# First version of a four-layer residual graph-attention stack (8-head GAT, GELU layer, two ELU layers) in direct Bass, with hand-written semaphores across all engines

A Trainium2 kernel in raw Bass, reviewed for correctness before it was run.

## The reference

~~~python
import numpy as np
import jax
import jax.numpy as jnp
def _softmax(x, axis=-1):
    return jax.nn.softmax(x, axis=axis)
def _gelu(x):
    return jax.nn.gelu(x, approximate=True)
def _silu(x):
    return jax.nn.silu(x)
def _sigmoid(x):
    return jax.nn.sigmoid(x)
def _layernorm(x, axis=-1, eps=1e-05):
    m = jnp.mean(x, axis=axis, keepdims=True)
    v = jnp.var(x, axis=axis, keepdims=True)
    return (x - m) / jnp.sqrt(v + eps)
def _scatter_add(tgt, idx, src, axis=0):
    return tgt.at[idx].add(src)
def _segment_sum(src, seg, n):
    return jax.ops.segment_sum(src, seg, n)
kernel_name = 'mk_adj_preln_d4_adj_r2_61ffff'
def setup_inputs(seed: int=0):
    np.random.seed(seed)
    _w = jnp.asarray
    def _rec_inputs():
        import jax
        import jax.numpy as jnp
        _gk = jax.random.key(seed)
        x = -0.000929 + 1 * jax.random.normal(jax.random.fold_in(_gk, 1), (2048, 128), jnp.float32)
        _a = jax.random.bernoulli(jax.random.fold_in(_gk, 2), 0.0078125, (2048, 2048))
        adj = _a.astype(jnp.int32)
        return (x, adj)
    x, adj = _rec_inputs()
    def _L0_gnn_setup():
        import jax, jax.numpy as jnp
        import numpy as np
        N, F_IN, NHID, NHEADS, OUTDIM = (2048, 128, 128, 8, 128)
        ALPHA = 0.2
        NEG = -9000000000000000.0
        def _gat(x, adj, W_heads, a1, a2, W_out, b_out):
            Wh = jnp.einsum('nf,hfd->hnd', x, W_heads)
            s1 = jnp.einsum('hnd,hd->hn', Wh, a1)
            s2 = jnp.einsum('hnd,hd->hn', Wh, a2)
            e = s1[:, :, None] + s2[:, None, :]
            e = jnp.where(e > 0, e, ALPHA * e)
            e = jnp.where(adj[None, :, :] > 0, e, NEG)
            att = jax.nn.softmax(e, axis=-1)
            hp = jnp.einsum('hnm,hmd->hnd', att, Wh)
            hp = jax.nn.elu(hp)
            feat = jnp.transpose(hp, (1, 0, 2)).reshape(N, NHEADS * NHID)
            return feat @ W_out + b_out
        key = jax.random.key(seed)
        ks = jax.random.split(key, 7)
        x = jax.random.normal(ks[0], (N, F_IN), jnp.float32)
        adj = jax.random.randint(ks[1], (N, N), 0, 2, jnp.int32)
        W_heads = jax.random.normal(ks[2], (NHEADS, F_IN, NHID), jnp.float32) * (1.414 / np.sqrt(F_IN))
        a1 = jax.random.normal(ks[3], (NHEADS, NHID), jnp.float32) * 0.1
        a2 = jax.random.normal(ks[4], (NHEADS, NHID), jnp.float32) * 0.1
        W_out = jax.random.normal(ks[5], (NHID * NHEADS, OUTDIM), jnp.float32) * (1.0 / np.sqrt(NHID * NHEADS))
        b_out = jnp.zeros((OUTDIM,), jnp.float32)
        return {'x': x, 'adj': adj, 'W_heads': W_heads, 'a1': a1, 'a2': a2, 'W_out': W_out, 'b_out': b_out}
    _L0_gnn_all = _L0_gnn_setup()
    _L0_gnn_in = {k: v for k, v in _L0_gnn_all.items() if k in ('W_heads', 'a1', 'a2', 'W_out', 'b_out')}
    del _L0_gnn_all
    def _L1_gnn_setup():
        import jax, jax.numpy as jnp
        import numpy as np
        N_NODES = 4096
        IN_F = 128
        OUT_F = 128
        ALPHA = 0.2
        key = jax.random.key(seed)
        k1, k2, k3, k4 = jax.random.split(key, 4)
        X = jax.random.normal(k1, (N_NODES, IN_F), dtype=jnp.float32)
        A = jax.random.randint(k2, (N_NODES, N_NODES), 0, 2, dtype=jnp.int32)
        W = jax.random.normal(k3, (OUT_F, IN_F), dtype=jnp.float32) * (1.0 / np.sqrt(IN_F))
        r = jax.random.normal(k4, (2 * OUT_F, 1), dtype=jnp.float32)
        return {'X': X, 'A': A, 'W': W, 'r': r}
    _L1_gnn_all = _L1_gnn_setup()
    _L1_gnn_in = {k: v for k, v in _L1_gnn_all.items() if k in ('W', 'r')}
    del _L1_gnn_all
    def _L2_gnn_setup():
        import jax, jax.numpy as jnp
        import numpy as np
        N = 4096
        IN_F = 128
        OUT_F = 128
        ALPHA = 0.2
        NEG_INF = -1000000000000.0
        def _xavier(key, shape, gain=1.414):
            fan_in, fan_out = (shape[0], shape[1])
            bound = gain * np.sqrt(6.0 / (fan_in + fan_out))
            return jax.random.uniform(key, shape, jnp.float32, -bound, bound)
        key = jax.random.key(seed)
        k1, k2, k3, k4 = jax.random.split(key, 4)
        inp = jax.random.normal(k1, (N, IN_F), jnp.float32)
        adj = jax.random.randint(k2, (N, N), 0, 2, jnp.int32)
        W = _xavier(k3, (IN_F, OUT_F))
        a = _xavier(k4, (2 * OUT_F, 1))
        return {'inp': inp, 'adj': adj, 'W': W, 'a': a}
    _L2_gnn_all = _L2_gnn_setup()
    _L2_gnn_in = {k: v for k, v in _L2_gnn_all.items() if k in ('W', 'a')}
    del _L2_gnn_all
    def _L3_gnn_setup():
        import jax, jax.numpy as jnp
        import numpy as np
        ALPHA = 0.2
        NEG_INF = -9000000000000000.0
        key = jax.random.key(seed)
        k1, k2, k3, k4 = jax.random.split(key, 4)
        N, F_in, F_out = (4096, 128, 128)
        x = jax.random.normal(k1, (N, F_in), dtype=jnp.float32)
        adj = jax.random.randint(k2, (N, N), 0, 2, dtype=jnp.int32)
        W = jax.random.normal(k3, (F_in, F_out), dtype=jnp.float32) * (1.0 / np.sqrt(F_in))
        a = jax.random.normal(k4, (2 * F_out, 1), dtype=jnp.float32) * 0.05
        return {'x': x, 'adj': adj, 'W': W, 'a': a}
    _L3_gnn_all = _L3_gnn_setup()
    _L3_gnn_in = {k: v for k, v in _L3_gnn_all.items() if k in ('W', 'a')}
    del _L3_gnn_all
    return {'x': x, 'adj': adj, 'L0_gnn_W_heads': _L0_gnn_in['W_heads'], 'L0_gnn_a1': _L0_gnn_in['a1'], 'L0_gnn_a2': _L0_gnn_in['a2'], 'L0_gnn_W_out': _L0_gnn_in['W_out'], 'L0_gnn_b_out': _L0_gnn_in['b_out'], 'L1_gnn_W': _L1_gnn_in['W'], 'L1_gnn_r': _L1_gnn_in['r'], 'L2_gnn_W': _L2_gnn_in['W'], 'L2_gnn_a': _L2_gnn_in['a'], 'L3_gnn_W': _L3_gnn_in['W'], 'L3_gnn_a': _L3_gnn_in['a']}
def reference(x, adj, L0_gnn_W_heads, L0_gnn_a1, L0_gnn_a2, L0_gnn_W_out, L0_gnn_b_out, L1_gnn_W, L1_gnn_r, L2_gnn_W, L2_gnn_a, L3_gnn_W, L3_gnn_a):
    import jax
    import jax.numpy as jnp
    def _L0_gnn_ref(x, adj, W_heads, a1, a2, W_out, b_out):
        import jax, jax.numpy as jnp
        import numpy as np
        N, F_IN, NHID, NHEADS, OUTDIM = (2048, 128, 128, 8, 128)
        ALPHA = 0.2
        NEG = -9000000000000000.0
        def _gat(x, adj, W_heads, a1, a2, W_out, b_out):
            Wh = jnp.einsum('nf,hfd->hnd', x, W_heads)
            s1 = jnp.einsum('hnd,hd->hn', Wh, a1)
            s2 = jnp.einsum('hnd,hd->hn', Wh, a2)
            e = s1[:, :, None] + s2[:, None, :]
            e = jnp.where(e > 0, e, ALPHA * e)
            e = jnp.where(adj[None, :, :] > 0, e, NEG)
            att = jax.nn.softmax(e, axis=-1)
            hp = jnp.einsum('hnm,hmd->hnd', att, Wh)
            hp = jax.nn.elu(hp)
            feat = jnp.transpose(hp, (1, 0, 2)).reshape(N, NHEADS * NHID)
            return feat @ W_out + b_out
        return _gat(x, adj, W_heads, a1, a2, W_out, b_out)
    def _L1_gnn_ref(X, A, W, r):
        import jax, jax.numpy as jnp
        import numpy as np
        N_NODES = 4096
        IN_F = 128
        OUT_F = 128
        ALPHA = 0.2
        Wh = X @ W.T
        F_out = Wh.shape[-1]
        r_src = r[:F_out, 0]
        r_dst = r[F_out:, 0]
        s_i = Wh @ r_src
        s_j = Wh @ r_dst
        e = s_i[:, None] + s_j[None, :]
        e = jnp.where(e >= 0, e, ALPHA * e)
        e = jnp.where(A == 0, -jnp.inf, e)
        attention = jax.nn.softmax(e, axis=1)
        output = attention @ Wh
        return jax.nn.gelu(output, approximate=False)
    def _L2_gnn_ref(inp, adj, W, a):
        import jax, jax.numpy as jnp
        import numpy as np
        N = 4096
        IN_F = 128
        OUT_F = 128
        ALPHA = 0.2
        NEG_INF = -1000000000000.0
        def _xavier(key, shape, gain=1.414):
            fan_in, fan_out = (shape[0], shape[1])
            bound = gain * np.sqrt(6.0 / (fan_in + fan_out))
            return jax.random.uniform(key, shape, jnp.float32, -bound, bound)
        h = inp @ W
        a1 = a[:OUT_F, 0]
        a2 = a[OUT_F:, 0]
        s1 = h @ a1
        s2 = h @ a2
        e = jax.nn.leaky_relu(s1[:, None] + s2[None, :], negative_slope=ALPHA)
        att = jnp.where(adj > 0, e, NEG_INF)
        att = jax.nn.softmax(att, axis=1)
        h_prime = att @ h
        return jax.nn.elu(h_prime)
    def _L3_gnn_ref(x, adj, W, a):
        import jax, jax.numpy as jnp
        import numpy as np
        ALPHA = 0.2
        NEG_INF = -9000000000000000.0
        h = x @ W
        F_out = h.shape[1]
        a1 = a[:F_out, 0]
        a2 = a[F_out:, 0]
        s1 = h @ a1
        s2 = h @ a2
        e = jax.nn.leaky_relu(s1[:, None] + s2[None, :], negative_slope=ALPHA)
        scores = jnp.where(adj > 0, e, NEG_INF)
        attention = jax.nn.softmax(scores, axis=1)
        h_prime = attention @ h
        return jax.nn.elu(h_prime)
    h = jnp.maximum(_layernorm(x, axis=-1), 0.0)
    x = x + _L0_gnn_ref(h, adj, L0_gnn_W_heads, L0_gnn_a1, L0_gnn_a2, L0_gnn_W_out, L0_gnn_b_out)
    h = jnp.maximum(_layernorm(x, axis=-1), 0.0)
    x = x + _L1_gnn_ref(h, adj, L1_gnn_W, L1_gnn_r)
    h = jnp.maximum(_layernorm(x, axis=-1), 0.0)
    x = x + _L2_gnn_ref(h, adj, L2_gnn_W, L2_gnn_a)
    h = jnp.maximum(_layernorm(x, axis=-1), 0.0)
    x = x + _L3_gnn_ref(h, adj, L3_gnn_W, L3_gnn_a)
    return x
_drawn_inputs = setup_inputs
def setup_inputs(seed=0):
    import zlib
    import numpy as np
    out = dict(_drawn_inputs(seed))
    spreads = {'L0_gnn_b_out': (0.0, 0.1)}
    factors = {'L3_gnn_a': 3.9}
    for name, (base, spread) in spreads.items():
        noise = np.random.default_rng([zlib.crc32(name.encode()), seed]).standard_normal(out[name].shape)
        drawn = base * np.exp(spread * noise) if base else spread * noise
        out[name] = jnp.asarray(drawn.astype(out[name].dtype))
    for name, factor in factors.items():
        out[name] = (out[name] * factor).astype(out[name].dtype)
    return out
~~~

## The kernel

A first version; none has passed the check yet.

The kernel runs four pre-norm attention layers with x, V and a bf16 transposed adjacency mask resident in SBUF. Leaky-ReLU softmax weights are factored as v·max(rho, t), so one VectorE instruction per source tile makes 128×1024 masked weights. TensorE multiplies them by V, which carries the denominator in a 129th column. Heads run in hardware loops over two destination halves, and the previous half's normalisation, ELU and output projection are slipped into the current half. For the eight heads, rho rows go through DRAM and are broadcast back to all partitions, one half at a time.

~~~python
import concourse.bass as bass
from concourse import mybir
from contextlib import ExitStack
def gat_stack(nc, x, adj_t, w0, a1, a2, w_out, b_out, w1_t, r1, w2, av2, w3, av3, out):
    fp32, bf16, i32 = mybir.dt.float32, mybir.dt.bfloat16, mybir.dt.int32
    ALU, ACT, AX = mybir.AluOpType, mybir.ActivationFunctionType, mybir.AxisListType
    N, D = x.shape
    H = w0.shape[0]
    P = 128
    NT = N // P
    CH = N // 2
    NK = CH // P
    VW = D + 1
    RING = 4
    PER_BANK = 512 // VW
    NB = -(-NK // PER_BANK)
    STAGE = 4
    ALPHA, EPS = 0.2, 1e-5
    U1, U2 = 2 * H, 2 * H + 2
    ctx = ExitStack()
    with ctx:
        def sb(name, shape, dt=fp32):
            return ctx.enter_context(nc.sbuf_tensor(name, shape, dt))
        def sem(name):
            return ctx.enter_context(nc.semaphore(name))
        adjT = sb("adjT", [P, NT, N], bf16)
        stage = sb("stage", [P, STAGE, CH], i32)
        probs = sb("probs", [P, RING, CH])
        rho = sb("rho", [P, N])
        rho_rows = sb("rho_rows", [H, N])
        V = sb("V", [P, NT, VW])
        X = sb("X", [P, NT, D])
        hT = sb("hT", [P, N])
        rows = sb("rows", [P, 2, NK, D])
        hpT = sb("hpT", [P, NK, P])
        W0 = sb("W0", [P, H, D])
        Wout = sb("Wout", [P, H, D])
        WL = sb("WL", [P, 3, D])
        a_rep = sb("a_rep", [P, 2, H * D])
        al_rep = sb("al_rep", [P, 3, 2, D])
        wa0 = sb("wa0", [P, 2, H])
        waL = sb("waL", [P, 3, 2])
        wa_now = sb("wa_now", [P, 2])
        bias_rep = sb("bias_rep", [P, D])
        mean_w = sb("mean_w", [P, H * D])
        ident = sb("ident", [P, P])
        stats = sb("stats", [P, NK, 6])
        mv = sb("mv", [P, NK, 2])
        nwt = sb("nwt", [P, 4, NK])
        seed = sb("seed", [P, NK], i32)
        hsum = sb("hsum", [P, 4])
        hmean = sb("hmean", [P, 2])
        cmax = sb("cmax", [P, H])
        c_row = sb("c_row", [H, 1])
        c_rep = sb("c_rep", [P, H])
        d_all = sb("d_all", [P, H, NT])
        t_all = sb("t_all", [P, H, NT])
        v_all = sb("v_all", [P, H, NT])
        t_now = sb("t_now", [P, NT])
        v_now = sb("v_now", [P, NT])
        den = sb("den", [P, 4, NK])
        rho_dram = nc.dram_tensor("rho_dram", (H, N), fp32, kind="Internal").ap()
        acc = ctx.enter_context(nc.psum_tensor("acc", [P, 2, NB, 512], fp32))
        side = ctx.enter_context(nc.psum_tensor("side", [P, 2, 512], fp32))
        score_bank = acc[:, 1, 2, :]
        s1_banks = [acc[:, 1, 0, :], acc[:, 1, 1, :], side[:, 0, :], side[:, 1, :]]
        x_in = sem("x_in")
        w_in = sem("w_in")
        adj_in = [sem(f"adj_in{s}") for s in range(STAGE)]
        ident_zero = sem("ident_zero")
        ident_ready = sem("ident_ready")
        adj_ready = sem("adj_ready")
        wa_ready = sem("wa_ready")
        dve_step = sem("dve_step")
        act_step = sem("act_step")
        norm_ready = sem("norm_ready")
        h_ready = sem("h_ready")
        hT_psum = sem("hT_psum")
        hT_ready = sem("hT_ready")
        s2_psum = sem("s2_psum")
        cmax_ready = sem("cmax_ready")
        cmaxT_psum = sem("cmaxT_psum")
        c_row_ready = sem("c_row_ready")
        c_psum = sem("c_psum")
        d_ready = sem("d_ready")
        tv_ready = sem("tv_ready")
        s1_psum = sem("s1_psum")
        r_ready = sem("r_ready")
        rho_ready = sem("rho_ready")
        rho_stored = sem("rho_stored")
        rho_in = sem("rho_in")
        hmean_ready = sem("hmean_ready")
        meanw_psum = sem("meanw_psum")
        meanw_ready = sem("meanw_ready")
        wh_psum = sem("wh_psum")
        v_ready = sem("v_ready")
        probs_ready = sem("probs_ready")
        summed = sem("summed")
        rden_ready = sem("rden_ready")
        rows_copied = sem("rows_copied")
        rows_fixed = sem("rows_fixed")
        act_ready = sem("act_ready")
        elu_ready = sem("elu_ready")
        hpT_psum = sem("hpT_psum")
        hpT_ready = sem("hpT_ready")
        proj_psum = sem("proj_psum")
        x_added = sem("x_added")
        out_done = sem("out_done")
        block = ctx.enter_context(nc.Block())
        x_v = x.rearrange("(t p) d -> p t d", p=P)
        out_v = out.rearrange("(t p) d -> p t d", p=P)
        def group(c, k):
            return acc[:, c, k // PER_BANK, (k % PER_BANK) * VW:(k % PER_BANK) * VW + VW]
        @block.sync
        def _(sp):
            for c in range(2):
                sp.dma_start(X[:, c * NK:(c + 1) * NK, :], x_v[:, c * NK:(c + 1) * NK, :]).then_inc(x_in, 16)
            sp.dma_start(W0[:, :, :], w0.rearrange("h f d -> f h d")).then_inc(w_in, 16)
            sp.dma_start(Wout[:, :, :], w_out.rearrange("(h d) o -> d h o", h=H)).then_inc(w_in, 16)
            for l, w in enumerate((w1_t, w2, w3)):
                sp.dma_start(WL[:, l, :], w).then_inc(w_in, 16)
            for s, a in enumerate((a1, a2)):
                sp.dma_start(a_rep[:, s, :], a.rearrange("(o h) d -> o (h d)", o=1).to_broadcast([P, H * D])).then_inc(w_in, 16)
            for l, a in enumerate((r1, av2, av3)):
                sp.dma_start(al_rep[:, l, :, :].rearrange("p s d -> p (s d)"),
                             a.rearrange("k o -> o k").to_broadcast([P, 2 * D])).then_inc(w_in, 16)
            sp.dma_start(bias_rep[:, :], b_out.rearrange("(o d) -> o d", o=1).to_broadcast([P, D])).then_inc(w_in, 16)
            for n in range(2 * NT):
                c, j = n // NT, n % NT
                if n >= STAGE:
                    sp.wait_ge(adj_ready, n - STAGE + 1)
                sp.dma_start(stage[:, n % STAGE, :], adj_t[j * P:(j + 1) * P, c * CH:(c + 1) * CH]).then_inc(adj_in[n % STAGE], 16)
        @block.gpsimd
        def _(pool):
            nc.gpsimd.memset(ident[:, :], 0.0).then_inc(ident_zero, 1)
            pool.wait_ge(ident_zero, 1)
            nc.gpsimd.affine_select(out=ident[:, :], in_=ident[:, :], compare_op=ALU.not_equal, fill=1.0,
                                    base=0, pattern=[[-1, P]], channel_multiplier=1).then_inc(ident_ready, 1)
            for n in range(2 * NT):
                c, j = n // NT, n % NT
                pool.wait_ge(adj_in[n % STAGE], 16 * (n // STAGE + 1))
                nc.gpsimd.tensor_scalar(adjT[:, j, c * CH:(c + 1) * CH], stage[:, n % STAGE, :], 1.0, 0.0,
                                        ALU.min, ALU.max).then_inc(adj_ready, 1)
            pool.wait_ge(rho_ready, 4)
            pool.dma_start(rho_dram[:, :], rho_rows[:, :]).then_inc(rho_stored, 16)
            pool.wait_ge(rho_stored, 16)
            def load_rho(h, c):
                pool.dma_start(rho[:, c * CH:(c + 1) * CH],
                               rho_dram[bass.ds(h, 1), c * CH:(c + 1) * CH].to_broadcast([P, CH])).then_inc(rho_in, 16)
            load_rho(0, 0)
            load_rho(0, 1)
            with pool.Fori(0, H - 1) as h:
                for c in range(2):
                    pool.wait_ge(probs_ready, h * (2 * NT) + (c + 1) * NT)
                    load_rho(h + 1, c)
        @block.tensor
        def _(pe):
            def prologue(n, heads, wa_s1, wa_s2, w_cols, mean):
                if heads > 1:
                    pe.wait_ge(ident_ready, 1)
                for r in range(4):
                    c = r // 2
                    pe.wait_ge(h_ready, n * 2 + c + 1)
                    if r >= 2:
                        pe.wait_ge(hT_ready, n * 4 + r - 1)
                    for k in range(4):
                        last = nc.tensor.transpose(side[:, r % 2, k * P:(k + 1) * P],
                                                   rows[:, c, (r % 2) * 4 + k, :], ident[:, :])
                    last.then_inc(hT_psum, 1)
                pe.wait_ge(hT_ready, n * 4 + 4)
                pe.wait_ge(wa_ready, n + 1)
                for j in range(NT):
                    last = nc.tensor.matmul(score_bank[:, j * heads:(j + 1) * heads], hT[:, j * P:(j + 1) * P],
                                            wa_s2, start=True, stop=True)
                last.then_inc(s2_psum, 1)
                for k in range(4):
                    last = nc.tensor.matmul(s1_banks[k][0:wa_s1.shape[1], :], wa_s1, hT[:, k * 512:(k + 1) * 512],
                                            start=True, stop=True)
                    last.then_inc(s1_psum, 1)
                pe.wait_ge(cmax_ready, n + 1)
                nc.tensor.transpose(score_bank[0:heads, 256:256 + P], cmax[:, 0:heads], ident[:, :]).then_inc(cmaxT_psum, 1)
                pe.wait_ge(c_row_ready, n + 1)
                nc.tensor.matmul(score_bank[:, 384:384 + heads], c_row[0:heads, 0:1].to_broadcast([heads, P]),
                                 ident[0:heads, 0:heads], start=True, stop=True).then_inc(c_psum, 1)
                if mean:
                    pe.wait_ge(hmean_ready, n + 1)
                    pe.wait_ge(r_ready, n * 4 + 4)
                    for k in range(-(-heads * D // 512)):
                        cols = min(512, heads * D)
                        last = nc.tensor.matmul(s1_banks[k][:, 0:cols], hmean[:, 1:2].to_broadcast([P, P]),
                                                w_cols[:, k * cols:(k + 1) * cols], start=True, stop=True)
                    last.then_inc(meanw_psum, 1)
            def project(q, w, before):
                for g in range(4):
                    if g < 2:
                        before()
                    else:
                        pe.wait_ge(v_ready, q * 4 + g - 1)
                    for k in range(4):
                        j = 4 * g + k
                        last = nc.tensor.matmul(side[:, g % 2, k * D:(k + 1) * D], hT[:, j * P:(j + 1) * P], w,
                                                start=True, stop=True)
                    last.then_inc(wh_psum, 1)
            def unit(u, c, q, aside=None):
                for j in range(NT):
                    if j == 0 and not (isinstance(u, int) and u < 2):
                        pe.wait_ge(rows_copied, u - 1)
                    if c == 0 and j % 4 == 0:
                        pe.wait_ge(v_ready, q * 4 + j // 4 + 1)
                    pe.wait_ge(probs_ready, u * NT + j + 1)
                    for k in range(NK):
                        last = nc.tensor.matmul(group(c, k), probs[:, j % RING, k * P:(k + 1) * P], V[:, j, :],
                                                start=(j == 0 and k % PER_BANK == 0), stop=(j == NT - 1),
                                                skip_group_check=True)
                    last.then_inc(summed, 1)
                    if aside is not None and j == 8:
                        pe.wait_ge(v_ready, q * 4 + 4)
                        transpose_rows(u - 1)
                    if aside is not None and j == 11:
                        out_projection(u - 1, aside)
            def transpose_rows(u):
                pe.wait_ge(elu_ready, u + 1)
                if not (isinstance(u, int) and u == 0):
                    pe.wait_ge(x_added, 2 * u)
                for b in range(2):
                    for k in range(4):
                        last = nc.tensor.transpose(side[:, b, k * P:(k + 1) * P], rows[:, 0, 4 * b + k, :], ident[:, :])
                    last.then_inc(hpT_psum, 1)
            def out_projection(u, w):
                for b in range(2):
                    pe.wait_ge(hpT_ready, 2 * u + b + 1)
                    for k in range(4):
                        last = nc.tensor.matmul(side[:, b, k * D:(k + 1) * D], hpT[:, 4 * b + k, :], w,
                                                start=True, stop=True)
                    last.then_inc(proj_psum, 1)
            pe.wait_ge(w_in, 11 * 16)
            prologue(0, H, wa0[:, 0, :], wa0[:, 1, :], W0[:, :, :].rearrange("p h d -> p (h d)"), True)
            project(0, W0[:, 0, :], lambda: pe.wait_ge(meanw_ready, 1))
            unit(0, 0, 0)
            with pe.Fori(0, H - 1) as h:
                unit(2 * h + 1, 1, h, aside=Wout[:, bass.ds(h, 1), :].rearrange("p a d -> p (a d)"))
                project(h + 1, W0[:, bass.ds(h + 1, 1), :].rearrange("p a d -> p (a d)"),
                        lambda: pe.wait_ge(x_added, 4 * h + 2))
                unit(2 * h + 2, 0, h + 1, aside=Wout[:, bass.ds(h, 1), :].rearrange("p a d -> p (a d)"))
            unit(2 * H - 1, 1, H - 1, aside=Wout[:, H - 1, :])
            transpose_rows(2 * H - 1)
            out_projection(2 * H - 1, Wout[:, H - 1, :])
            wa_rep = wa_now[:, 0:1].to_broadcast([P, P])
            prologue(1, 1, wa_rep, wa_now[:, 1:2], None, False)
            project(H, WL[:, 0, :], lambda: pe.wait_ge(r_ready, 8))
            unit(U1, 0, H)
            unit(U1 + 1, 1, H)
            with pe.Fori(0, 2) as l:
                w = WL[:, bass.ds(l + 1, 1), :].rearrange("p a d -> p (a d)")
                prologue(l + 2, 1, wa_rep, wa_now[:, 1:2], w, True)
                project(l + (H + 1), w, lambda: pe.wait_ge(r_ready, l * 4 + 12))
                unit(2 * l + U2, 0, l + (H + 1))
                unit(2 * l + (U2 + 1), 1, l + (H + 1))
        @block.scalar
        def _(act):
            def prologue(n, heads, mean, mean_n):
                for c in range(2):
                    act.wait_ge(norm_ready, n * 2 + c + 1)
                    for k in range(NK):
                        last = nc.scalar.activation(rows[:, c, k, :], X[:, c * NK + k, :], ACT.Relu,
                                                    bias=nwt[:, 3, k:k + 1], scale=nwt[:, 0, k:k + 1])
                    last.then_inc(h_ready, 1)
                    for r in range(2 * c, 2 * c + 2):
                        act.wait_ge(hT_psum, n * 4 + r + 1)
                        nc.scalar.activation(hT[:, r * 512:(r + 1) * 512], side[:, r % 2, :], ACT.Copy,
                                             accum_out=hsum[:, r:r + 1]).then_inc(hT_ready, 1)
                act.wait_ge(d_ready, n + 1)
                t_out = t_all[:, :, :] if heads > 1 else t_now[:, :]
                v_out = v_all[:, :, :] if heads > 1 else v_now[:, :]
                d_in = d_all[:, :, :] if heads > 1 else d_all[:, 0, :]
                nc.scalar.activation(t_out, d_in, ACT.Exp, scale=1 - ALPHA).then_inc(tv_ready, 1)
                nc.scalar.activation(v_out, d_in, ACT.Exp, scale=ALPHA).then_inc(tv_ready, 1)
                r_buf = rho_rows if heads > 1 else rho
                for k in range(4):
                    act.wait_ge(r_ready, n * 4 + k + 1)
                    nc.scalar.activation(r_buf[:, k * 512:(k + 1) * 512], r_buf[:, k * 512:(k + 1) * 512], ACT.Exp,
                                         scale=-(1 - ALPHA)).then_inc(rho_ready, 1)
                if mean:
                    act.wait_ge(meanw_psum, mean_n)
                    for k in range(-(-heads * D // 512)):
                        cols = min(512, heads * D)
                        last = nc.scalar.activation(mean_w[:, k * cols:(k + 1) * cols], s1_banks[k][:, 0:cols], ACT.Copy)
                    last.then_inc(meanw_ready, 1)
            def scale_v(q):
                for g in range(4):
                    act.wait_ge(wh_psum, q * 4 + g + 1)
                    if g == 0:
                        nc.scalar.activation(V[:, :, D], v_now[:, :], ACT.Copy)
                    for k in range(4):
                        last = nc.scalar.activation(V[:, 4 * g + k, 0:D], side[:, g % 2, k * D:(k + 1) * D], ACT.Copy,
                                                    scale=v_now[:, 4 * g + k:4 * g + k + 1])
                    last.then_inc(v_ready, 1)
            def copy_rows(u, c):
                act.wait_ge(rden_ready, u + 1)
                for k in range(NK):
                    last = nc.scalar.activation(rows[:, 0, k, :], group(c, k)[:, 0:D], ACT.Copy, scale=den[:, 3, k:k + 1])
                last.then_inc(rows_copied, 1)
            def elu_parts(u, done):
                act.wait_ge(rows_fixed, done)
                nc.scalar.activation(rows[:, 1, :, :], rows[:, 0, :, :], ACT.Exp).then_inc(act_step, 1)
                act.wait_ge(act_step, done)
                nc.scalar.activation(rows[:, 1, :, :], rows[:, 1, :, :], ACT.Relu, bias=1.0, scale=-1.0).then_inc(act_ready, 1)
            def copy_transposed(u):
                for b in range(2):
                    act.wait_ge(hpT_psum, 2 * u + b + 1)
                    nc.scalar.activation(hpT[:, 4 * b:4 * b + 4, :], side[:, b, :].rearrange("p (k i) -> p k i", k=4),
                                         ACT.Copy).then_inc(hpT_ready, 1)
            def finish(u, c):
                copy_rows(u, c)
                elu_parts(u, u + 1)
                copy_transposed(u)
            prologue(0, H, True, 1)
            act.wait_ge(tv_ready, 2)
            nc.scalar.activation(v_now[:, :], v_all[:, 0, :], ACT.Copy).then_inc(tv_ready, 1)
            act.wait_ge(tv_ready, 3)
            scale_v(0)
            with act.Fori(0, H - 1) as h:
                finish(2 * h, 0)
                nc.scalar.activation(v_now[:, :], v_all[:, bass.ds(h + 1, 1), :].rearrange("p a t -> p (a t)"),
                                     ACT.Copy).then_inc(tv_ready, 1)
                act.wait_ge(tv_ready, h + 4)
                scale_v(h + 1)
                finish(2 * h + 1, 1)
            finish(2 * H - 2, 0)
            finish(2 * H - 1, 1)
            prologue(1, 1, False, None)
            act.wait_ge(tv_ready, H + 4)
            scale_v(H)
            for c in range(2):
                copy_rows(U1 + c, c)
                act.wait_ge(rows_copied, U1 + c + 1)
                nc.scalar.activation(rows[:, 1, :, :], rows[:, 0, :, :], ACT.Gelu).then_inc(act_ready, 1)
            with act.Fori(0, 2) as l:
                prologue(l + 2, 1, True, l + 2)
                act.wait_ge(tv_ready, 2 * l + (H + 6))
                scale_v(l + (H + 1))
                for c in range(2):
                    copy_rows(2 * l + (U2 + c), c)
                    elu_parts(2 * l + (U2 + c), 2 * l + (U1 + c + 1))
        @block.vector
        def _(dve):
            steps = [0]
            class Link:
                base = 0
            def link(ins):
                steps[0] += 1
                ins.then_inc(dve_step, 1)
                dve.wait_ge(dve_step, Link.base + steps[0])
            def norm(n):
                for c in range(2):
                    if c == 1:
                        dve.wait_ge(h_ready, n * 2 + 1)
                    for k in range(NK):
                        last = nc.vector.bn_stats(stats[:, k, :], X[:, c * NK + k, :])
                    link(last)
                    for k in range(NK):
                        last = nc.vector.bn_aggr(mv[:, k, :], stats[:, k, :])
                    link(last)
                    y, v, s, m = nwt[:, 0, :], nwt[:, 1, :], nwt[:, 2, :], nwt[:, 3, :]
                    link(nc.vector.tensor_scalar(v, mv[:, :, 1], EPS, None, ALU.add))
                    link(nc.vector.tensor_scalar(seed[:, :], v.bitcast(i32), -0.5, 1597463007.0, ALU.mult, ALU.add))
                    g = seed[:, :].bitcast(fp32)
                    for it in range(4):
                        link(nc.vector.scalar_tensor_tensor(s, g, -0.5, g, ALU.mult, ALU.mult))
                        link(nc.vector.tensor_tensor(s, s, v, ALU.mult))
                        link(nc.vector.scalar_tensor_tensor(y, s, 1.5, g, ALU.add, ALU.mult))
                        g = y
                    nc.vector.scalar_tensor_tensor(m, mv[:, :, 0], -1.0, y, ALU.mult, ALU.mult).then_inc(norm_ready, 1)
            def prologue(n, heads, mean):
                norm(n)
                dve.wait_ge(s2_psum, n + 1)
                s2 = score_bank[:, 0:NT * heads].rearrange("p (t h) -> p h t", h=heads)
                nc.vector.tensor_reduce(cmax[:, 0:heads], s2, AX.X, ALU.max).then_inc(cmax_ready, 1)
                if mean:
                    dve.wait_ge(hT_ready, n * 4 + 4)
                    link(nc.vector.tensor_reduce(hmean[:, 0:1], hsum[:, :], AX.X, ALU.add))
                    nc.vector.tensor_scalar(hmean[:, 1:2], hmean[:, 0:1], 1.0 / N, None, ALU.mult).then_inc(hmean_ready, 1)
                else:
                    nc.vector.memset(hmean[:, :], 0.0).then_inc(hmean_ready, 1)
                dve.wait_ge(cmaxT_psum, n + 1)
                nc.vector.tensor_reduce(c_row[0:heads, :], score_bank[0:heads, 256:256 + P], AX.X, ALU.max).then_inc(c_row_ready, 1)
                dve.wait_ge(c_psum, n + 1)
                link(nc.vector.tensor_copy(c_rep[:, 0:heads], score_bank[:, 384:384 + heads]))
                if heads > 1:
                    for k in range(heads):
                        last = nc.vector.tensor_scalar(d_all[:, k, :], s2[:, k, :], c_rep[:, k:k + 1], None, ALU.subtract)
                else:
                    last = nc.vector.tensor_scalar(d_all[:, 0, :], score_bank[:, 0:NT], c_rep[:, 0:1], None, ALU.subtract)
                last.then_inc(d_ready, 1)
                r_buf, c_s = (rho_rows, c_row) if heads > 1 else (rho, c_rep)
                for k in range(4):
                    dve.wait_ge(s1_psum, n * 4 + k + 1)
                    m = heads if heads > 1 else P
                    nc.vector.tensor_scalar(r_buf[0:m, k * 512:(k + 1) * 512], s1_banks[k][0:m, :], c_s[0:m, 0:1], 0.0,
                                            ALU.add, ALU.max).then_inc(r_ready, 1)
            def unit(u, c, before, asides=()):
                for j in range(NT):
                    before(j)
                    if not (isinstance(u, int) and u * NT + j < RING):
                        dve.wait_ge(summed, u * NT + j - RING + 1)
                    nc.vector.scalar_tensor_tensor(probs[:, j % RING, :], rho[:, c * CH:(c + 1) * CH], t_now[:, j:j + 1],
                                                   adjT[:, j, c * CH:(c + 1) * CH], ALU.max, ALU.mult).then_inc(probs_ready, 1)
                    for at, work in asides:
                        if at == j:
                            work()
            def denominators(u, c, empties):
                dve.wait_ge(summed, (u + 1) * NT)
                full = NK // PER_BANK
                nc.vector.tensor_copy(den[:, 0, 0:full * PER_BANK].rearrange("p (b g) -> p b g", g=PER_BANK),
                                      acc[:, c, 0:full, D:D + PER_BANK * VW - D:VW])
                link(nc.vector.tensor_copy(den[:, 0, full * PER_BANK:NK],
                                           acc[:, c, full, D:D + (NK - full * PER_BANK - 1) * VW + 1:VW]))
                if empties:
                    nc.vector.tensor_scalar(den[:, 1, :], den[:, 0, :], 0.0, None, ALU.is_equal)
                    link(nc.vector.scalar_tensor_tensor(den[:, 2, :], den[:, 0, :], 0.0, den[:, 0, :], ALU.is_equal, ALU.add))
                    nc.vector.reciprocal(den[:, 3, :], den[:, 2, :]).then_inc(rden_ready, 1)
                else:
                    nc.vector.reciprocal(den[:, 3, :], den[:, 0, :]).then_inc(rden_ready, 1)
            def fill_empty(u, w):
                dve.wait_ge(rows_copied, u + 1)
                for k in range(NK):
                    last = nc.vector.scalar_tensor_tensor(rows[:, 0, k, :], w, den[:, 1, k:k + 1], rows[:, 0, k, :],
                                                          ALU.mult, ALU.add)
                last.then_inc(rows_fixed, 1)
            def elu(u, done):
                dve.wait_ge(act_ready, done)
                ins = nc.vector.scalar_tensor_tensor(rows[:, 0, :, :], rows[:, 0, :, :], 0.0, rows[:, 1, :, :],
                                                     ALU.max, ALU.subtract)
                return ins
            def add_projection(u, c):
                for b in range(2):
                    dve.wait_ge(proj_psum, 2 * u + b + 1)
                    at = X[:, c * NK + 4 * b:c * NK + 4 * b + 4, :]
                    nc.vector.tensor_tensor(at, at, side[:, b, :].rearrange("p (k d) -> p k d", k=4), ALU.add).then_inc(x_added, 1)
            def head0_asides(u, c, w):
                return ((3, lambda: denominators(u, c, True)),
                        (5, lambda: fill_empty(u, w)),
                        (7, lambda: elu(u, u + 1).then_inc(elu_ready, 1)),
                        (15, lambda: add_projection(u, c)))
            dve.wait_ge(w_in, 11 * 16)
            for s in range(2):
                link(nc.vector.tensor_tensor(probs[:, s, :], W0[:, :, :].rearrange("p h d -> p (h d)"), a_rep[:, s, :], ALU.mult))
                nc.vector.tensor_reduce(wa0[:, s, :], probs[:, s, :].rearrange("p (h d) -> p h d", h=H), AX.X, ALU.add)
                link(nc.vector.tensor_tensor(al_rep[:, :, s, :], al_rep[:, :, s, :], WL[:, :, :], ALU.mult))
            link(nc.vector.tensor_reduce(waL[:, :, :], al_rep[:, :, :, :], AX.X, ALU.add))
            nc.vector.memset(wa_now[:, :], 0.0).then_inc(wa_ready, 1)
            dve.wait_ge(x_in, 32)
            prologue(0, H, True)
            dve.wait_ge(h_ready, 2)
            link(nc.vector.tensor_tensor(X[:, :, :], X[:, :, :], bias_rep[:, :].rearrange("p (a d) -> p a d", a=1).to_broadcast([P, NT, D]), ALU.add))
            dve.wait_ge(tv_ready, 1)
            link(nc.vector.tensor_copy(t_now[:, :], t_all[:, 0, :]))
            dve.wait_ge(meanw_ready, 1)
            def first_waits(u):
                def before(j):
                    if j == 0:
                        dve.wait_ge(rho_in, (u + 1) * 16)
                    if isinstance(u, int) and u == 0:
                        dve.wait_ge(adj_ready, j + 1)
                return before
            unit(0, 0, first_waits(0))
            outside = steps[0]
            steps[0] = 0
            with dve.Fori(0, H - 1) as h:
                PER = 1 + 2 * 2
                Link.base = h * PER + outside
                w = mean_w[:, bass.ds(h * D, D)]
                def rho_and_adj(j):
                    if j == 0:
                        dve.wait_ge(rho_in, (2 * h + 2) * 16)
                    dve.wait_ge(adj_ready, NT + j + 1)
                unit(2 * h + 1, 1, rho_and_adj, head0_asides(2 * h, 0, w))
                link(nc.vector.tensor_copy(t_now[:, :], t_all[:, bass.ds(h + 1, 1), :].rearrange("p a t -> p (a t)")))
                unit(2 * h + 2, 0, first_waits(2 * h + 2), head0_asides(2 * h + 1, 1, w))
                assert steps[0] == PER
            Link.base = 0
            steps[0] = outside + (H - 1) * PER
            w = mean_w[:, (H - 1) * D:H * D]
            unit(2 * H - 1, 1, first_waits(2 * H - 1), head0_asides(2 * H - 2, 0, w))
            for _, work in head0_asides(2 * H - 1, 1, w):
                work()
            nothing = lambda j: None
            dve.wait_ge(x_added, 4 * H)
            nc.vector.tensor_copy(wa_now[:, :], waL[:, 0, :]).then_inc(wa_ready, 1)
            prologue(1, 1, False)
            dve.wait_ge(tv_ready, H + 3)
            dve.wait_ge(rho_ready, 8)
            def finish_gelu(u, c):
                denominators(u, c, False)
                dve.wait_ge(act_ready, u + 1)
                at = X[:, c * NK:(c + 1) * NK, :]
                link(nc.vector.tensor_tensor(at, at, rows[:, 1, :, :], ALU.add))
            unit(U1, 0, nothing)
            unit(U1 + 1, 1, nothing, ((3, lambda: denominators(U1, 0, False)),
                                      (7, lambda: (dve.wait_ge(act_ready, U1 + 1), link(nc.vector.tensor_tensor(
                                          X[:, 0:NK, :], X[:, 0:NK, :], rows[:, 1, :, :], ALU.add))))))
            finish_gelu(U1 + 1, 1)
            outside = steps[0]
            steps[0] = 0
            with dve.Fori(0, 2) as l:
                PER = 42
                Link.base = l * PER + outside
                dve.wait_ge(summed, (2 * l + U2) * NT)
                nc.vector.tensor_copy(wa_now[:, :], waL[:, bass.ds(l + 1, 1), :].rearrange("p a s -> p (a s)")).then_inc(wa_ready, 1)
                prologue(l + 2, 1, True)
                dve.wait_ge(tv_ready, 2 * l + (H + 5))
                dve.wait_ge(rho_ready, 4 * l + 12)
                w = mean_w[:, 0:D]
                def finish_elu(c):
                    u, done = 2 * l + (U2 + c), 2 * l + (U1 + 1 + c)
                    at = X[:, c * NK:(c + 1) * NK, :]
                    def add():
                        link(elu(u, 2 * l + (U2 + 1 + c)))
                        link(nc.vector.tensor_tensor(at, at, rows[:, 0, :, :], ALU.add))
                        if c == 0:
                            return
                    return ((3, lambda: denominators(u, c, True)), (5, lambda: fill_empty(u, w)), (7, add))
                unit(2 * l + U2, 0, nothing)
                dve.wait_ge(meanw_ready, l + 2)
                unit(2 * l + (U2 + 1), 1, nothing, finish_elu(0))
                for _, work in finish_elu(1):
                    work()
                assert steps[0] == PER
            nc.vector.tensor_copy(hmean[:, 0:1], X[:, NT - 1, 0:1]).then_inc(out_done, 1)
        @block.sync
        def _(sp):
            sp.wait_ge(out_done, 1)
            sp.dma_start(out_v, X[:, :, :]).then_inc(out_done, 16)
            sp.wait_ge(out_done, 17)
_INS = ["x", "adj_t", "L0_gnn_W_heads", "L0_gnn_a1", "L0_gnn_a2", "L0_gnn_W_out", "L0_gnn_b_out", "L1_gnn_W_t",
        "L1_gnn_r", "L2_gnn_W", "L2_gnn_a", "L3_gnn_W", "L3_gnn_a"]
def kernel(**inputs):
    import numpy as _np
    import concourse.bacc as _bacc
    from concourse import mybir as _mybir
    from concourse.bass_utils import run_bass_kernel_spmd as _run
    laid = dict(inputs)
    laid["adj_t"] = _np.asarray(inputs["adj"]).T
    laid["L1_gnn_W_t"] = _np.asarray(inputs["L1_gnn_W"]).T
    nc = _bacc.Bacc("TRN2", target_bir_lowering=False, num_devices=1)
    arrays, args = {}, []
    for name in _INS:
        a = _np.ascontiguousarray(laid[name])
        arrays[f"in_{name}_dram"] = a
        args.append(nc.dram_tensor(f"in_{name}_dram", a.shape, _mybir.dt.from_np(a.dtype), kind="ExternalInput").ap())
    out = nc.dram_tensor("out_0_dram", inputs["x"].shape, _mybir.dt.float32, kind="ExternalOutput").ap()
    gat_stack(nc, *args, out)
    r = _run(nc, [arrays], core_ids=[0])
    return r.results[0]["out_0_dram"]
~~~

## The check

The check is the build for the chip, then a run in the instruction-level simulator with its race detector on. The run must end, and the outputs must be finite and agree with the reference within bounds. The ways it can end:

A. it passes
B. a data race: two accesses to the same memory (SBUF, PSUM or DRAM) that nothing orders, a PSUM bank conflict among them
C. a semaphore race: a wait that different increments can meet, or an increment or clear that is not ordered with a wait and can change what the wait sees
D. deadlock or hang: instructions wait on each other for ever, whether the build finds the cycle, the simulator stops, or the run times out
E. NaN or inf turns up in an output or on the way
F. wrong values: finite, but they differ from the reference by more than the check allows
G. a read of memory that was never written or still holds another tile's data, or an access out of bounds
H. the build refuses the kernel: no space, an operand or instruction that the hardware rules do not allow, or a check of the builder such as low-precision accumulation
I. the chip stops the program with an error

## The review, before the run

**Space.** SBUF adds up to about 180 KB per partition: adjT 64 KiB, stage and probs 16 KiB each, and the rest under 85 KB. That is below the roughly 208 KiB usable. `acc` takes 6 PSUM banks and `side` takes 2, so all 8 are used. Three groups of 129 columns fill 387 of a bank's 512.

**PSUM accumulation.** `start=(j == 0 and k % PER_BANK == 0)` clears the bank's bits once, and the other groups' first matmuls then overwrite. This fits the Trainium skill's PSUM page.

**Reuse of `acc`.** Unit u waits `rows_copied >= u-1`, so `copy_rows(u-2)` is done. The denominator read precedes that through `rden_ready`. In the prologue, `r_ready` and `meanw_ready` release the score and s1 banks before the c=1 unit.

**Reuse of `side`.** `hT_ready`, `r_ready`, `v_ready`, `x_added` and `hpT_ready` cover the hand-overs. Where PE writes one bank while ACT or DVE reads, the reader is on the other bank.

**Probs ring.** The wait is `summed >= u*NT + j - RING + 1`, and 16 is a multiple of 4. This is safe, with no cycle: at j=8 PE needs `elu_ready` from DVE's j=7 aside, and PE has already incremented `summed` for j=8.

**Counts.**
- `tv_ready` is 3, then 10 after seven trips, 12 after layer 1, then 14 and 16. This matches `H+4` and `2*l+(H+6)`.
- `act_ready` is 16 after the heads and 18 after GELU, so the ELU loop starts at 19. `rows_fixed` and `act_step` skip GELU and start at 17. Both match.
- DVE links: the head loop has 1+2·2=5. The last loop has 32+2+4+4=42. Both asserts hold.
- `x_added` ends at 32 = 4H, and `meanw_psum` runs 1, 2, 3.

**Same-engine hazards.** DVE chains go through `link`, and ACT's exp-then-relu goes through `act_step`. `v_now` goes through `tv_ready`.

**Mathematics.** With d ≤ 0, v·max(rho, t) gives the softmax weight in both branches. Layouts agree: source m=j·128+p is on partitions, and destination tile c·8+k is in `group`. Newton's four steps reach fp32 accuracy. ELU as max(x,0) − relu(1−exp x) is right. Mean degree is 16, so empty rows are very unlikely. No buffer is read before it is written.

**DMA semaphores.** `x_in` (32) and `w_in` (176) are waited only at their full totals. `adj_in` has one semaphore per stage slot, and a slot is reissued only after `adj_ready`.

`rho_in` is different. Pool issues `load_rho(0, 0)` and `load_rho(0, 1)` back to back, both incrementing `rho_in` by 16. No completion wait stands between them.

DVE's `dve.wait_ge(rho_in, (u + 1) * 16)` at u=0 asks for only 16 of the 32. A mix of both transfers' increments can meet it before the first half of `rho` has landed.

The loop repeats this. `load_rho(h+1, 0)` waits only for `probs_ready` at h·32+16. It can therefore be in flight with `load_rho(h, 1)` when DVE waits for (2h+2)·16.

The Trainium skill's DMA page says that two DMAs in flight on one semaphore make an intermediate threshold meaningless. It also says that sharing a queue does not order their completion. A semaphore of its own for each half, or a Pool wait between loads, would cure it. `rho_in` deserves the least trust. Only a detector that treats Pool's DMAs as first-in, first-out would let it through.

**Smaller doubts.** `out_done` is raised by 1 by DVE before a DMA adds 16. The DMA page's rule is a dedicated semaphore that is zero at first DMA use. `@block.sync` is used twice. `bias=1.0` and the register-valued waits rely on the builder accepting them.

Chances: A 19%, B 7%, C 54%, D 3%, E 2%, F 3%, G 1%, H 10%, I 1%.

Forecast: C

## The result

The version failed with a semaphore race.

~~~text
SemaphoreRace: DVE (I-2537) waits for semaphore $127 rho_in >= 16, which can be met by Pool (I-199) (incremented it to 16) and also by Pool (I-200) (incremented it to 32): on hardware the wait may pass after either.
~~~

## The repair

A later version passed the same check. Against the failing version:

~~~diff
--- before.py
+++ after.py
@@ -88,7 +88,7 @@
         r_ready = sem("r_ready")
         rho_ready = sem("rho_ready")
         rho_stored = sem("rho_stored")
-        rho_in = sem("rho_in")
+        rho_in = [sem(f"rho_in{c}") for c in range(2)]
         hmean_ready = sem("hmean_ready")
         meanw_psum = sem("meanw_psum")
         meanw_ready = sem("meanw_ready")
@@ -146,7 +146,7 @@
             pool.wait_ge(rho_stored, 16)
             def load_rho(h, c):
                 pool.dma_start(rho[:, c * CH:(c + 1) * CH],
-                               rho_dram[bass.ds(h, 1), c * CH:(c + 1) * CH].to_broadcast([P, CH])).then_inc(rho_in, 16)
+                               rho_dram[bass.ds(h, 1), c * CH:(c + 1) * CH].to_broadcast([P, CH])).then_inc(rho_in[c], 16)
             load_rho(0, 0)
             load_rho(0, 1)
             with pool.Fori(0, H - 1) as h:
@@ -358,6 +358,7 @@
                     for k in range(NK):
                         last = nc.vector.bn_stats(stats[:, k, :], X[:, c * NK + k, :])
                     link(last)
+                    nc.vector.memset(nwt[:, 2, :], 0.0)
                     for k in range(NK):
                         last = nc.vector.bn_aggr(mv[:, k, :], stats[:, k, :])
                     link(last)
@@ -456,14 +457,14 @@
             dve.wait_ge(tv_ready, 1)
             link(nc.vector.tensor_copy(t_now[:, :], t_all[:, 0, :]))
             dve.wait_ge(meanw_ready, 1)
-            def first_waits(u):
+            def first_waits(u, h, c):
                 def before(j):
                     if j == 0:
-                        dve.wait_ge(rho_in, (u + 1) * 16)
+                        dve.wait_ge(rho_in[c], (h + 1) * 16)
                     if isinstance(u, int) and u == 0:
                         dve.wait_ge(adj_ready, j + 1)
                 return before
-            unit(0, 0, first_waits(0))
+            unit(0, 0, first_waits(0, 0, 0))
             outside = steps[0]
             steps[0] = 0
             with dve.Fori(0, H - 1) as h:
@@ -472,16 +473,17 @@
                 w = mean_w[:, bass.ds(h * D, D)]
                 def rho_and_adj(j):
                     if j == 0:
-                        dve.wait_ge(rho_in, (2 * h + 2) * 16)
+                        dve.wait_ge(rho_in[1], (h + 1) * 16)
                     dve.wait_ge(adj_ready, NT + j + 1)
                 unit(2 * h + 1, 1, rho_and_adj, head0_asides(2 * h, 0, w))
+                dve.wait_ge(probs_ready, (2 * h + 2) * NT)
                 link(nc.vector.tensor_copy(t_now[:, :], t_all[:, bass.ds(h + 1, 1), :].rearrange("p a t -> p (a t)")))
-                unit(2 * h + 2, 0, first_waits(2 * h + 2), head0_asides(2 * h + 1, 1, w))
+                unit(2 * h + 2, 0, first_waits(2 * h + 2, h + 1, 0), head0_asides(2 * h + 1, 1, w))
                 assert steps[0] == PER
             Link.base = 0
             steps[0] = outside + (H - 1) * PER
             w = mean_w[:, (H - 1) * D:H * D]
-            unit(2 * H - 1, 1, first_waits(2 * H - 1), head0_asides(2 * H - 2, 0, w))
+            unit(2 * H - 1, 1, first_waits(2 * H - 1, H - 1, 1), head0_asides(2 * H - 2, 0, w))
             for _, work in head0_asides(2 * H - 1, 1, w):
                 work()
             nothing = lambda j: None
~~~

## Which parts matter

Each of these was run through the same check:

- only the part of the repair at lines 361 to 361 (from `for k in range(NK):`) of the failing version: failed with a semaphore race, as before
- the repair without its part at lines 361 to 361 (from `for k in range(NK):`) of the failing version: passed the check

## Why

**The fault.** Two DMAs increment one semaphore while both may be in flight, and a reader waits for a value below the total of both. Every half of `rho`, for both destination halves, increments the same semaphore: `rho_dram[bass.ds(h, 1), c * CH:(c + 1) * CH].to_broadcast([P, CH])).then_inc(rho_in, 16)`. Before its loop, Pool issues `load_rho(0, 0)` and `load_rho(0, 1)` with nothing between them.

**The message, counted out.** DVE waits with `dve.wait_ge(rho_in, (u + 1) * 16)`. The threshold is 16 only at u=0, so the reported wait is the one that `unit(0, 0, first_waits(0))` makes at j=0. The increments to 16 and 32 are the first two on the semaphore, which are the two loads issued before the loop.

The wait needs `rho[:, 0:CH]`, which `load_rho(0, 0)` writes. Nothing makes that load finish before `load_rho(0, 1)` starts. If increments of both loads add up to 16, DVE can read a half of `rho` that is not yet complete.

**The same shape inside the loop.** On trip h, DVE waits for `(2 * h + 2) * 16` before unit 2h+1, which needs the second half of head h. Pool issues `load_rho(h + 1, 0)` once `probs_ready` reaches h·32+16, that is after unit 2h, and does not wait for `load_rho(h, 1)` to land. The two can overlap. The tool printed only the first wait, so no run shows a separate report for these.

**What removes it.** The repair makes `rho_in` a list with one semaphore per half, increments `rho_in[c]`, and waits for `(h + 1) * 16` on the matching one. All the `rho_in` and `first_waits` edits belong to this.

It is a cure, not only a silencing. On `rho_in[c]`, load h+1 is issued after `pool.wait_ge(probs_ready, h * (2 * NT) + (c + 1) * NT)`, so after unit 2h+c has produced its sixteenth tile. That unit waited at j=0 for `rho_in[c]` to reach (h+1)·16. Load h+1 of a half therefore starts only after DVE has passed its wait for load h. Each threshold is met by one load alone.

**What has nothing to do with it.** The added `nc.vector.memset(nwt[:, 2, :], 0.0)` is irrelevant. Alone it failed with a semaphore race as before, and the repair without it passed.

**What the evidence does not settle.** The added `dve.wait_ge(probs_ready, (2 * h + 2) * NT)` touches neither `rho_in` nor the reported wait. It orders the overwrite of `t_now` after DVE's own last read of it in unit 2h+1. No run leaves it out on its own, so whether the check needs it once the semaphore is split is open.

Keeping one semaphore and having Pool wait for each load before issuing the next would also order the increments. That is not run.

## On a chip

Yes, it could do harm: DVE could start on a half of `rho` that has not fully landed and produce wrong weights with no error. This rests on the Trainium skill's page "DMA: Bandwidth & Descriptors", which says a shared semaphore can pass early on increments of a later DMA and reports stale data seen that way on trn2; no chip run of this kernel is shown.

## The review in hindsight

The forecast was right. The deciding step was to ask how many loads can be outstanding on `rho_in` before each wait has passed: "DVE's `dve.wait_ge(rho_in, (u + 1) * 16)` at u=0 asks for only 16 of the 32." That is the wait in the tool's message, and the contrast with `x_in`, `w_in` and the per-slot `adj_in` list made it stand out. Of the two cures it named, the repair used a semaphore per half.

One point was left unexamined, though no run shows it to be a fault. Under same-engine hazards the review wrote "DVE chains go through `link`". A `link` after the `t_now` copy orders later readers of the new value. No semaphore orders the copy after the last `scalar_tensor_tensor` of unit 2h+1, which still reads the old one. The repair added a `probs_ready` wait at that place, and the review did not examine it. The doubts over `out_done`, the second `@block.sync` and `bias=1.0` were not borne out by the check: all three are unchanged in the version that passed. That pass does not settle, for a chip, the rule that a DMA semaphore be zero at its first DMA use, which `out_done` does not keep.

## What to carry to other kernels

For every DMA semaphore, count how many transfers can be in flight on it before each wait has passed. With several in flight, a wait for less than the total of all transfers issued on it by then does not show that any particular one of those in flight has landed, even when one engine issued them in order. Give each buffer half or slot its own semaphore, then check that the next load on it is issued only after the reader has passed its wait for the previous one. Do not infer that an added line mattered because it came with the repair: here the `memset` did nothing for the fault.
